# Splitting the second layer's accumulation over two DRAM tables, with a pipelined final sum, and moving the one-hot's iota operand to PSUM

A Trainium2 kernel in raw Bass, reviewed for correctness before it was run.

## The reference

~~~python
import numpy as np
import jax
import jax.numpy as jnp
def _softmax(x, axis=-1):
    return jax.nn.softmax(x, axis=axis)
def _gelu(x):
    return jax.nn.gelu(x, approximate=True)
def _silu(x):
    return jax.nn.silu(x)
def _sigmoid(x):
    return jax.nn.sigmoid(x)
def _layernorm(x, axis=-1, eps=1e-05):
    m = jnp.mean(x, axis=axis, keepdims=True)
    v = jnp.var(x, axis=axis, keepdims=True)
    return (x - m) / jnp.sqrt(v + eps)
def _scatter_add(tgt, idx, src, axis=0):
    return tgt.at[idx].add(src)
def _segment_sum(src, seg, n):
    return jax.ops.segment_sum(src, seg, n)
kernel_name = 'mk_gnn_preln_d2_gnn_r8_c65a3f'
def setup_inputs(seed: int=0):
    np.random.seed(seed)
    _w = jnp.asarray
    def _rec_inputs():
        import jax
        import jax.numpy as jnp
        _gk = jax.random.key(seed)
        x = -0.000202 + 1 * jax.random.normal(jax.random.fold_in(_gk, 1), (12500, 128), jnp.float32)
        _s = jax.random.randint(jax.random.fold_in(_gk, 2), (100000,), 0, 12500, jnp.int32)
        _d = jax.random.randint(jax.random.fold_in(_gk, 3), (100000,), 0, 12500, jnp.int32)
        _loop = jnp.arange(12500, dtype=jnp.int32)
        src = jnp.concatenate([_s, _d, _loop])
        dst = jnp.concatenate([_d, _s, _loop])
        _o = jnp.argsort(dst, stable=True)
        src = src[_o]
        dst = dst[_o]
        edge_attr_128 = -5.16925e-05 + 1.00005 * jax.random.normal(jax.random.fold_in(_gk, 11), (212500, 128), jnp.float32)
        return (x, src, dst, edge_attr_128)
    x, src, dst, edge_attr_128 = _rec_inputs()
    def _L0_gnn_setup():
        import jax, jax.numpy as jnp
        import numpy as np
        N_NODES = 6250
        N_EDGES = 200000
        IN_F = 128
        HEADS = 4
        HEAD_DIM = 32
        NEG_SLOPE = 0.2
        key = jax.random.key(seed)
        k1, k2, k3, k4 = jax.random.split(key, 4)
        x = jax.random.normal(k1, (N_NODES, IN_F), dtype=jnp.float32)
        edge_index = jax.random.randint(k2, (2, N_EDGES), 0, N_NODES, dtype=jnp.int64)
        W = jax.random.normal(k3, (HEADS * HEAD_DIM, IN_F), dtype=jnp.float32) * (1.0 / np.sqrt(IN_F))
        a = jax.random.normal(k4, (HEADS, 2 * HEAD_DIM), dtype=jnp.float32) * (1.0 / np.sqrt(2 * HEAD_DIM))
        return {'x': x, 'edge_index': edge_index, 'W': W, 'a': a}
    _L0_gnn_all = _L0_gnn_setup()
    _L0_gnn_in = {k: v for k, v in _L0_gnn_all.items() if k in ('W', 'a')}
    del _L0_gnn_all
    def _L1_gnn_setup():
        import jax, jax.numpy as jnp
        import numpy as np
        N_NODES = 6250
        N_EDGES = 100000
        HIDDEN = 128
        key = jax.random.key(seed)
        ks = jax.random.split(key, 6)
        h = jax.random.normal(ks[0], (N_NODES, HIDDEN), dtype=jnp.float32)
        edge_indices = jax.random.randint(ks[1], (2, N_EDGES), 0, N_NODES, dtype=jnp.int64)
        edge_attr = jax.random.normal(ks[2], (N_EDGES, HIDDEN), dtype=jnp.float32)
        scale = 1.0 / np.sqrt(3 * HIDDEN)
        W_weight = jax.random.normal(ks[3], (3 * HIDDEN, HIDDEN), dtype=jnp.float32) * scale
        b_weight = jnp.zeros((HIDDEN,), dtype=jnp.float32)
        W_gate = jax.random.normal(ks[4], (3 * HIDDEN, HIDDEN), dtype=jnp.float32) * scale
        b_gate = jnp.zeros((HIDDEN,), dtype=jnp.float32)
        return {'h': h, 'edge_indices': edge_indices, 'edge_attr': edge_attr, 'W_weight': W_weight, 'b_weight': b_weight, 'W_gate': W_gate, 'b_gate': b_gate}
    _L1_gnn_all = _L1_gnn_setup()
    _L1_gnn_in = {k: v for k, v in _L1_gnn_all.items() if k in ('W_weight', 'b_weight', 'W_gate', 'b_gate')}
    del _L1_gnn_all
    return {'x': x, 'src': src, 'dst': dst, 'edge_attr_128': edge_attr_128, 'L0_gnn_W': _L0_gnn_in['W'], 'L0_gnn_a': _L0_gnn_in['a'], 'L1_gnn_W_weight': _L1_gnn_in['W_weight'], 'L1_gnn_b_weight': _L1_gnn_in['b_weight'], 'L1_gnn_W_gate': _L1_gnn_in['W_gate'], 'L1_gnn_b_gate': _L1_gnn_in['b_gate']}
def reference(x, src, dst, edge_attr_128, L0_gnn_W, L0_gnn_a, L1_gnn_W_weight, L1_gnn_b_weight, L1_gnn_W_gate, L1_gnn_b_gate):
    import jax
    import jax.numpy as jnp
    def _L0_gnn_ref(x, edge_index, W, a):
        import jax, jax.numpy as jnp
        import numpy as np
        N_NODES = 6250
        N_EDGES = 200000
        IN_F = 128
        HEADS = 4
        HEAD_DIM = 32
        NEG_SLOPE = 0.2
        N = x.shape[0]
        h = (x @ W.T).reshape(N, HEADS, HEAD_DIM)
        src, dst = (edge_index[0], edge_index[1])
        a_src = a[:, :HEAD_DIM]
        a_dst = a[:, HEAD_DIM:]
        h_src = h[src]
        h_dst = h[dst]
        att = jnp.einsum('ehd,hd->eh', h_src, a_src) + jnp.einsum('ehd,hd->eh', h_dst, a_dst)
        att = jax.nn.leaky_relu(att, negative_slope=NEG_SLOPE)
        msgs = att[..., None] * h_src
        out = jax.ops.segment_sum(msgs, dst, num_segments=N)
        return out.reshape(N, HEADS * HEAD_DIM)
    def _L1_gnn_ref(h, edge_indices, edge_attr, W_weight, b_weight, W_gate, b_gate):
        import jax, jax.numpy as jnp
        import numpy as np
        N_NODES = 6250
        N_EDGES = 100000
        HIDDEN = 128
        row = edge_indices[0]
        col = edge_indices[1]
        edge_input = jnp.concatenate([h[row], h[col], edge_attr], axis=-1)
        messages = jax.nn.relu(edge_input @ W_weight + b_weight)
        gates = jax.nn.sigmoid(edge_input @ W_gate + b_gate)
        messages = messages * gates
        h_new = jax.ops.segment_sum(messages, row, num_segments=h.shape[0])
        return h_new
    edge_index = jnp.stack([src, dst])
    h = jnp.maximum(_layernorm(x, axis=-1), 0.0)
    x = x + _L0_gnn_ref(h, edge_index, L0_gnn_W, L0_gnn_a)
    h = jnp.maximum(_layernorm(x, axis=-1), 0.0)
    x = x + _L1_gnn_ref(h, edge_index, edge_attr_128, L1_gnn_W_weight, L1_gnn_b_weight, L1_gnn_W_gate, L1_gnn_b_gate)
    return x
_drawn_inputs = setup_inputs
def setup_inputs(seed=0):
    import zlib
    import numpy as np
    out = dict(_drawn_inputs(seed))
    spreads = {'L1_gnn_b_weight': (0.0, 0.1), 'L1_gnn_b_gate': (0.0, 0.1)}
    factors = {}
    for name, (base, spread) in spreads.items():
        noise = np.random.default_rng([zlib.crc32(name.encode()), seed]).standard_normal(out[name].shape)
        drawn = base * np.exp(spread * noise) if base else spread * noise
        out[name] = jnp.asarray(drawn.astype(out[name].dtype))
    for name, factor in factors.items():
        out[name] = (out[name] * factor).astype(out[name].dtype)
    return out
~~~

## The kernel before

This version passed the check below.

Parts that the change does not touch are left out, as marked.

~~~python
from contextlib import ExitStack
import concourse.bass as bass
from concourse import mybir
P = 128
F = 128
HEADS, HD = 4, 32
J = 8
GE = J * P
U = 4
C = 4
PN = 125
NT = C * PN
TW = F + HEADS
YW = 2 * F + 8
XU = 4
B = 32
NODES_IN_BUCKET = 16
EPS = 1e-5
SLOPE = 0.2
FAR = -8.0
H = P // 2
LOW = 512
MIDDLE = 209 * LOW
ALU = mybir.AluOpType
ACT = mybir.ActivationFunctionType
AX = mybir.AxisListType
# ... lines 27 to 29 left out
def gnn_kernel(nc, x, src, dst, edge_attr, W, a, W_weight, b_weight, W_gate, b_gate, out):
    N, E = x.shape[0], src.shape[0]
    G = -(-E // (GE * U)) * U
    PAD = N + P
    PAD_SRC = -(-N // P) * P
    FULL, REST = E // GE, E % GE
    CH = [(k, min(P, G - k)) for k in range(0, G, P)]
    PADDED = [k for k, (g0, n) in enumerate(CH) if g0 + n > FULL]
    T = N // NT
    WINDOWS = -(-N // P)
    GU = G // U
    GC = G + U
    TAIL = (G + 1) * GE - E
    KH = 2 * G + 2
    assert N % NT == 0 and T % XU == 1 and T // XU >= 2
    assert GU >= 2 and FULL >= G - U and len(CH) == 2
    assert PAD_SRC < N + P and PAD_SRC < B * B * NODES_IN_BUCKET and (G + 1) * GE <= 2 * MIDDLE and TAIL % 4 == 0 and TAIL // 4 <= 4 * P and TAIL // 4 % 4 and U == 4
    with ExitStack() as ctx:
        def sb(name, shape, dt=F32):
            return ctx.enter_context(nc.sbuf_tensor(name, shape, dt))
        def sem(name):
            return ctx.enter_context(nc.semaphore(name))
        def sems(name, n):
            return [sem(f"{name}{i}") for i in range(n)]
        def dram(name, shape, dt=F32):
            return nc.dram_tensor(name, shape, dt, kind="Internal").ap()
        table0 = dram("table0", [N + P, TW])
        score_dst = dram("score_dst", [N + P, HEADS])
        x1 = dram("x1", [N + P, F])
        table_a = dram("table_a", [N + P, 2 * F])
        table_b = dram("table_b", [N + P, 2 * F])
        parts = dram("parts", [(G + 1) * GE, YW])
        iota_n = sb("iota_n", [P, P])
        iota_p = sb("iota_p", [P, 1])
        iota_b = sb("iota_b", [P, 4, B, J], BF16)
        iota_m = sb("iota_m", [P, 4, B])
        place = sb("place", [P, KH])
        dump = sb("dump", [P, J])
        dump_k = sb("dump_k", [P, J])
        ident = sb("ident", [P, P])
        ident_b = sb("ident_b", [P, P], BF16)
        before_b = sb("before_b", [P, 4, P], BF16)
        before_3 = sb("before_3", [B, 4, B])
        ones = sb("ones", [P, P])
        ones_b = sb("ones_b", [P, B], BF16)
        zeros = sb("zeros", [P, 2 * F])
        masks = sb("masks", [P, B], I32)
# ... lines 77 to 134 left out
        inside = sb("inside", [P, J])
        shift = sb("shift", [P, J])
        lin = sb("lin", [P, J, HEADS])
        to_edge = sb("to_edge", [P, 2, GE])
        to_node = sb("to_node", [P, 2, GE])
        msg = sb("msg", [P, 2, GE])
        x1w = sb("x1w", [P, F])
        x1o = sb("x1o", [P, F])
        eat = sb("eat", [P, 2, 4 * P])
        ps = ctx.enter_context(nc.psum_tensor("ps", [P, 8, 512], F32))
        spread = ps[:, 0:2, :]
        iota_ps = ps[:, 5, 0:P]
        att = ps[:, 5, P:P + J * HEADS].rearrange("p (j h) -> p j h", j=J)
        tp = ps[:, 6, :]
        ab = rows[:].rearrange("p s j f -> p s (j f)")[:, :, 0:2 * C * 2 * F].rearrange(
            "p s (h c f) -> p s h c f", h=2, c=C)
        flat_gat = gat[:].rearrange("p s f -> p (s f)")
        pre = flat_gat[:, 0:2 * J * 2 * F].rearrange("p (r j f) -> p r j f", r=2, j=J)
        sig = ea[:, 0:2, :].rearrange("p r (j f) -> p r j f", j=J)
        by_src = to_node[:].rearrange("p r n -> p (r n)").rearrange("p (s u a n) -> p s u a n", s=U, u=J // 2, a=2)
        sums = [x1o, x1w]
        HALVES = ((0, 0), (0, 1), (1, 0), (1, 1))
        def prep_int(k):
            return rows[:, k].rearrange("p j f -> p (j f)")[:, 0:2 * GE].bitcast(I32).rearrange(
                "p (s e) -> p s e", s=2)
# ... lines 160 to 182 left out
        nodes_done = sem("nodes_done")
        past_waits = sem("past_waits")
        pass_dve = sems("pass_dve", 3)
        pass_go, pass_done = sems("pass_go", 3), sems("pass_done", 3)
# ... lines 187 to 195 left out
        run_dve, digits_up = sem("run_dve"), sem("digits_up")
        equal_ps, earlier_up, places_ps, picked_up, pos_up = (
            sem("equal_ps"), sem("earlier_up"), sem("places_ps"), sem("picked_up"), sem("pos_up"))
        ea_in, bw_in = sems("ea_in", U), sems("bw_in", U)
        ea_tp, ea_t, z1_up, part_up = sem("ea_tp"), sem("ea_t"), sem("z1_up"), sem("part_up")
        dve1, sidx_up = sem("dve1"), sem("sidx_up")
        placed = sems("placed", U)
        all_placed = sem("all_placed")
        rows_in, aw_in = sems("rows_in", U), sems("aw_in", U)
        rel2_up, to_node2, to_edge_ps, to_edge2 = sem("rel2_up"), sem("to_node2"), sem("to_edge_ps"), sem("to_edge2")
        z2_up, pre_up, acts, m_up = sem("z2_up"), sem("pre_up"), sem("acts"), sem("m_up")
        sum_up, copied2 = sem("sum_up"), sem("copied2")
        added, sums_added = sem("added"), sem("sums_added")
        finished = sem("finished")
        N_PADS, N_CONST = 1 + 2 * len(PADDED), 32 + 2 * len(PADDED)
        N_WEIGHT = 16 * (1 + 2 * HEADS + 6 + 2)
        def node_rows(table, t):
            return table[bass.ds(t * NT, NT), :].rearrange("(p c) f -> p (c f)", c=C)
        def slot_rounds(s, layer):
            return layer * (T // XU + (1 if s == 0 else 0))
        block = ctx.enter_context(nc.Block())
        @block.sync
        def _(sp):
            sp.wait_ge(consts, N_PADS)
            for k, (g0, n) in enumerate(CH):
                full = max(0, min(n, FULL - g0))
                for s, arr in enumerate((src, dst)):
                    sp.dma_start(prep_int(k)[0:full, s, :], arr[g0 * GE:(g0 + full) * GE].rearrange(
                        "(g e) -> g e", e=GE)).then_inc(edges_in, 16)
                    if REST and g0 <= FULL < g0 + n:
                        sp.dma_start(prep_int(k)[full:full + 1, s, 0:REST],
# ... lines 227 to 240 left out
            def load_nodes(layer, t, i, s):
# ... lines 242 to 244 left out
                    sp.wait_ge(node_xn, T + t - XU + 1)
                sp.dma_start(xt[0:PN, s].rearrange("p c f -> p (c f)"),
                             node_rows(x1 if layer else x, t)).then_inc(x_in[s], 16)
            def nodes(layer):
                with sp.Fori(0, T // XU) as i:
                    for s in range(XU):
                        load_nodes(layer, XU * i + s, i, s)
                load_nodes(layer, T - 1, T // XU, 0)
                sp.wait_ge(nodes_done, layer + 1)
            def window_start(g):
                return sp.value_load(win_i[0:1, bass.ds(g, 1)], min_val=0, max_val=N)
            nodes(0)
            passes = sp.value_load(passes_i[0:1, 0, 2:3], min_val=1, max_val=WINDOWS)
            with sp.Fori(0, passes) as w:
                sp.wait_ge(pass_go[0], w + 1)
                sp.sem_inc(past_waits, 1)
                with sp.Fori(0, GU) as i:
                    for s in range(U):
                        sp.wait_ge(expanded, U * (w * GU + i) + s + 1)
                        sp.sem_inc(past_waits, 1)
                        first = window_start(U * i + s)
                        sp.dma_start(sdw[:, s, :], score_dst[bass.ds(first, P), :]).then_inc(sdw_in[s], 16)
                sp.sem_inc(pass_done[0], 1)
            sp.wait_ge(pass_done[0], 2 * passes + 1)
            sp.sem_inc(past_waits, 1)
            nodes(1)
            def load_edges(g, s, n):
# ... lines 272 to 286 left out
            def load_part(turn, g, s, n):
                sp.wait_ge(z1_up, 4 * (U * turn + s + 1))
                sp.sem_inc(past_waits, 1)
                first = window_start(g)
                sp.dma_start(nodes_w[:, s, :], table_b[bass.ds(first, P), :]).then_inc(bw_in[s], 16)
                load_edges(g, s, n)
            with sp.Fori(0, passes) as w:
                sp.wait_ge(pass_go[1], w + 1)
                sp.sem_inc(past_waits, 1)
                with sp.Fori(0, GU - 1) as i:
                    for s in range(U):
# ... lines 298 to 307 left out
            with sp.Fori(0, passes2) as w:
                sp.wait_ge(pass_go[2], w + 1)
                sp.sem_inc(past_waits, 1)
                with sp.Fori(0, GU) as i:
                    for s in range(U):
                        sp.wait_ge(pre_up, 4 * (U * (w * GU + i) + s + 1))
                        load_rows(U * i + s, s)
                        for side in range(2):
                            first = sp.value_load(win_src_i[0:1, bass.ds(2 * (U * i + s) + side, 1)], min_val=0, max_val=N)
                            sp.dma_start(nodes_w[side * H:(side + 1) * H, s, :], table_a[bass.ds(first, H), :]).then_inc(
                                aw_in[s], 16)
                sp.sem_inc(pass_done[2], 1)
            sp.wait_ge(pass_done[2], 2 * passes2 + 1)
            for k in range(4):
                rows_k = slice(k * (N // 4), (k + 1) * (N // 4))
                sp.dma_start(out[rows_k, :].rearrange("(p c) f -> p (c f)", p=PN),
                             x1[rows_k, :].rearrange("(p c) f -> p (c f)", p=PN)).then_inc(finished, 16)
            sp.wait_ge(finished, 64)
        @block.gpsimd
        def _(pool):
            step = [0]
            def const(ins):
                step[0] += 1
                ins.then_inc(consts, 1)
                pool.wait_ge(consts, step[0])
            const(nc.gpsimd.memset(a_diag[:], 0.0))
            for k in PADDED:
                const(nc.gpsimd.memset(prep_int(k)[:, 0, :], PAD_SRC))
                const(nc.gpsimd.memset(prep_int(k)[:, 1, :], PAD))
            const(nc.gpsimd.memset(ones[:], 1.0))
# ... lines 338 to 350 left out
            const(nc.gpsimd.iota(iota_m[:], [[0, 4], [1, B]], base=0, channel_multiplier=0,
                                 allow_small_or_imprecise_dtypes=True))
            const(nc.gpsimd.iota(iota_u, [[0, B], [1, J]], base=0, channel_multiplier=0,
                                 allow_small_or_imprecise_dtypes=True))
            const(nc.gpsimd.affine_select(out=ident[:], in_=ones[:], pattern=[[-1, P]], compare_op=ALU.is_equal,
                                          fill=0.0, base=0, channel_multiplier=1))
            const(nc.gpsimd.affine_select(out=before_3[:], in_=ones[0:B, :].rearrange("p (r n) -> p r n", r=4),
                                          pattern=[[0, 4], [1, B]], compare_op=ALU.is_gt, fill=0.0, base=0,
                                          channel_multiplier=-1))
            const(nc.gpsimd.memset(before_b[:], 0.0))
            const(nc.gpsimd.affine_select(out=before_b[:], in_=before_b[:], pattern=[[0, 4], [1, P]],
                                          compare_op=ALU.is_gt, fill=FAR, base=0, channel_multiplier=-1))
            for d in range(4):
                const(nc.gpsimd.tensor_copy(iota_b[:, d], iota_n[:, 0:B].unsqueeze(2).to_broadcast([P, B, J])))
            const(nc.gpsimd.tensor_copy(ident_b[:], ident[:]))
            const(nc.gpsimd.memset(zeros[:], 0.0))
            for at, n, mask, less in ((0, B, LOW - 1, LOW // 2), (B, B, 0x3FFFF - (LOW - 1), MIDDLE), (2 * B, 2 * B, 0, 0)):
                const(nc.gpsimd.memset(masks[at:at + n, :], mask))
                const(nc.gpsimd.memset(middle[at:at + n, :], float(less)))
            const(nc.gpsimd.memset(tail[:], 0.0))
            const(nc.gpsimd.memset(tail[:, :, 2 * F:2 * F + 1], float(PAD_SRC)))
            const(nc.gpsimd.memset(dstf[:, G:GC, :], float(PAD)))
            const(nc.gpsimd.memset(src_i[:, G:GC, :], 0))
            assert step[0] == N_CONST, step[0]
            for s in range(XU):
                at = N + P // XU * s
                for table, width, done in ((x1, F, x_stored), (score_dst, HEADS, t_stored),
                                           (table_b, 2 * F, t_stored)):
                    pool.dma_start(table[at:at + P // XU, :], zeros[0:P // XU, 0:width]).then_inc(done[s], 16)
            pool.dma_start(table_a[N:N + P, :], zeros[:]).then_inc(tails, 16)
            pool.dma_start(table0[N:N + P, :], zeros[:, 0:TW]).then_inc(tails, 16)
            per = TAIL // 4
            whole = per // 4
# ... lines 384 to 389 left out
            def store_x(t, s):
                pool.wait_ge(node_xn, t + 1)
                pool.sem_inc(past_waits, 1)
                pool.dma_start(node_rows(x1, t), xt[0:PN, s].rearrange("p c f -> p (c f)")).then_inc(x_stored[s], 16)
            def store_outs(layer, t, s):
                if layer == 0:
                    pool.wait_ge(node_out, t + 2)
                    pool.sem_inc(past_waits, 1)
                    pool.dma_start(node_rows(table0, t),
                                   t0[0:PN, s].rearrange("p c f -> p (c f)")).then_inc(t_stored[s], 16)
                    pool.dma_start(node_rows(score_dst, t),
                                   sd0[0:PN, s].rearrange("p c f -> p (c f)")).then_inc(t_stored[s], 16)
                else:
                    pool.wait_ge(b_second, 2 * t + 4)
                    pool.sem_inc(past_waits, 1)
                    pool.dma_start(node_rows(table_b, t),
                                   ab[0:PN, s, 1].rearrange("p c f -> p (c f)")).then_inc(t_stored[s], 16)
                    pool.wait_ge(a_second, 2 * t + 4)
                    pool.sem_inc(past_waits, 1)
                    pool.dma_start(node_rows(table_a, t),
                                   ab[0:PN, s, 0].rearrange("p c f -> p (c f)")).then_inc(t_stored[s], 16)
            def nodes(layer):
                if layer == 0:
# ... lines 413 to 434 left out
            with pool.Fori(0, passes) as w:
                with pool.Fori(0, GU) as i:
                    for s in range(U):
                        pool.wait_ge(slot_up, w * GC + U * i + s + 1)
                        pool.sem_inc(past_waits, 1)
                        for j in range(J):
                            nc.gpsimd.indirect_dma_start(
# ... lines 442 to 446 left out
            with pool.Fori(0, passes) as w:
                with pool.Fori(0, GU) as i:
                    turn = pool.snap(w * GU + i)
                    for s in range(U):
                        q = U * turn + s
                        pool.wait_ge(sidx_up, q + 1)
                        for j in range(J):
                            if j % 2 == 0:
                                pool.wait_ge(part_up, 4 * q + j // 2 + 5)
                                pool.sem_inc(past_waits, 1)
                            nc.gpsimd.indirect_dma_start(
                                out=parts, out_offset=bass.IndirectOffsetOnAxis(ap=sidx[:, s, j:j + 1], axis=0),
                                in_=rows[:, s, j, :], in_offset=None,
                                bounds_check=(G + 1) * GE - 1, oob_is_err=True,
                            ).then_inc(placed[s], 16)
            for s in range(U):
                pool.wait_ge(placed[s], 16 * J * GU * passes + 32)
            pool.sem_inc(all_placed, 1)
            passes2 = pool.value_load(passes_i[0:1, 1, 2:3], min_val=1, max_val=2 * WINDOWS)
            with pool.Fori(0, passes2) as w:
                pool.wait_ge(pass_go[2], w + 1)
                pool.sem_inc(past_waits, 1)
                with pool.Fori(0, GU) as i:
                    turn = pool.snap(w * GU + i)
                    for s in range(U):
                        q = U * turn + s
                        pool.wait_ge(copied2, 2 * q + 4)
                        for a in range(2):
                            pool.sem_inc(past_waits, 1)
                            first = pool.value_load(win_src_i[0:1, bass.ds(2 * (U * i + s) + a, 1)], min_val=0, max_val=N)
                            pool.dma_start(x1[bass.ds(first, H), :], sums[s % 2][a * H:(a + 1) * H, :],
                                           accum_op=ALU.add).then_inc(added, 16)
                            pool.wait_ge(added, 32 * q + 16 * (a + 1))
                        pool.sem_inc(sums_added, 1)
                pool.sem_inc(pass_done[2], 1)
        @block.tensor
        def _(pe):
            pe.wait_ge(consts, N_CONST)
            pe.wait_ge(weights, N_WEIGHT)
            pe.transpose(ps[:, 0, 0:F], w0[:], ident[:])
            pe.matmul(ps[:, 1, 0:2 * HEADS], w0[:], a_diag[:], start=True, stop=True)
            pe.matmul(ps[:, 2, 0:2 * F], ones[0:1, :], bias_row[:], start=True, stop=True).then_inc(w_ps, 1)
            pe.wait_ge(prep_diag, 1)
            for c in range(4):
                mmi = pe.matmul(ps[:, 4 + c // 2, (c % 2) * P:(c % 2) * P + P], ones[:], diag[:, c, :],
# ... lines 492 to 713 left out
        def _(act):
# ... lines 715 to 722 left out
            def root(n, s):
                act.wait_ge(node_var, n + 1)
                nc.scalar.activation(std[0:PN, s, :], mv[0:PN, s, :, 1], ACT.Sqrt,
                                     bias=eps[0:PN, :]).then_inc(node_std, 1)
            def relu_out(layer, t, s):
                act.wait_ge(node_tp, t + layer * T + 1)
                nc.scalar.activation(ht[:, s % 2], tp[:, 0:NT], ACT.Relu).then_inc(node_ht, 1)
            def outs(layer, t, i, s):
                act.wait_ge(t_stored[s], 32 * (i + slot_rounds(s, layer) + 1))
                if layer == 0:
                    act.wait_ge(node_ps, t + 1)
                    nc.scalar.activation(t0[0:PN, s], ps[0:PN, 0:C, 0:TW], ACT.Copy)
                    nc.scalar.activation(sd0[0:PN, s], ps[0:PN, 0:C, TW:TW + HEADS], ACT.Copy).then_inc(node_out, 1)
                    return
                for h in range(2):
                    act.wait_ge(half_up, 2 * t + h + 1)
                    nc.scalar.activation(ab[0:PN, s, 0, 2 * h], ps[0:PN, 2 * h, 0:2 * F], ACT.Copy).then_inc(a_first, 1)
                    act.wait_ge(b_first, 2 * t + h + 1)
                    nc.scalar.activation(ab[0:PN, s, 0, 2 * h + 1], ps[0:PN, 2 * h + 1, 0:2 * F],
# ... lines 742 to 761 left out
            with act.Fori(0, passes) as w:
                act.wait_ge(pass_go[0], w + 1)
                act.sem_inc(past_waits, 1)
                with act.Fori(0, GU) as i:
                    turn = act.snap(w * GU + i)
                    for s in range(U):
                        q = U * turn + s
                        act.sem_inc(past_waits, 1)
                        first = act.value_load(win_i[0:1, bass.ds(U * i + s, 1)], min_val=0, max_val=N)
                        for h in range(2):
# ... lines 772 to 774 left out
                        act.wait_ge(x1_st, 16 * (q + 1))
                        act.sem_inc(past_waits, 1)
                        act.dma_start(x1w[:], x1[bass.ds(first, P), :]).then_inc(x1_in, 16)
                        act.wait_ge(acc_up, q + 1)
                        nc.scalar.activation(x1o[:], ps[:, 4, 0:F], ACT.Copy).then_inc(copied0, 1)
                        act.wait_ge(copied0, q + 3)
                        act.dma_start(x1[bass.ds(first, P), :], x1o[:]).then_inc(x1_st, 16)
                        for h in range(2):
                            act.wait_ge(equal_ps, 2 * q + h + 1)
# ... lines 784 to 812 left out
            def evict_sums(s, q):
                act.wait_ge(sum_up, q + 5)
                act.wait_ge(sums_added, q + 1)
                for a in range(2):
                    nc.scalar.activation(sums[s % 2][a * H:(a + 1) * H, :], ps[a * H:(a + 1) * H, 2 + a, 0:F],
                                         ACT.Copy).then_inc(copied2, 1)
            def by_src_step(s, q, first):
                evict_edges(s, q)
                if s > 0 or not first:
# ... lines 822 to 824 left out
            with act.Fori(0, passes2) as w:
                act.wait_ge(pass_go[2], w + 1)
                act.sem_inc(past_waits, 1)
                for s in range(U):
                    by_src_step(s, w * G + s, True)
                with act.Fori(0, GU - 1) as i:
                    turn = act.snap(w * GU + i + 1)
                    for s in range(U):
                        by_src_step(s, U * turn + s, False)
                gate(U - 1, w * G + G - 1)
                for s in range(1, U):
                    evict_sums(s, w * G + G - U + s)
        @block.vector
        def _(dve):
            dve.sem_inc(expanded, U)
            dve.sem_inc(picked_up, 2)
            dve.sem_inc(digits_up, 1)
            dve.sem_inc(z1_up, 4 * U)
            dve.sem_inc(pre_up, 4 * U)
            dve.sem_inc(z2_up, 8)
            dve.sem_inc(m_up, 4)
            dve.sem_inc(sum_up, 4)
            dve.sem_inc(sums_added, 2)
            dve.sem_inc(b_second, 2)
            for k in range(3):
                dve.sem_inc(pass_done[k], 1)
            step = [0]
            def link(ins):
                step[0] += 1
                ins.then_inc(prep_dve, 1)
                dve.wait_ge(prep_dve, step[0])
            dve.wait_ge(edges_in, 64 * len(CH))
            link(nc.vector.memset(ends[:], 0.0))
            for k, (g0, n) in enumerate(CH):
# ... lines 859 to 866 left out
            link(nc.vector.tensor_tensor(ends[:, 2:4], ends[:, 2:4], ends[:, 0:2], ALU.subtract))
            dve.wait_ge(consts, N_CONST)
            for c in range(4):
                link(nc.vector.tensor_scalar(diag[:, c, :], ident[:], ends[:, c:c + 1], None, ALU.mult))
            dve.sem_inc(prep_diag, 1)
            dve.wait_ge(w_ps, 1)
            nc.vector.tensor_copy(w0t[:, 0:F], ps[:, 0, 0:F]).then_inc(w_sb, 1)
            nc.vector.tensor_copy(w0t[:, F:TW + HEADS], ps[:, 1, 0:2 * HEADS]).then_inc(w_sb, 1)
            nc.vector.tensor_copy(bias[:], ps[:, 2, 0:2 * F]).then_inc(w_sb, 1)
            dve.wait_ge(prep_ps, 1)
# ... lines 877 to 893 left out
                            to[:, g0:g0 + n, 4 * h:4 * h + 4].rearrange("p g j -> p j g"),
                            ps[:, 4 * k + 2 * s + h, :].rearrange("p (j g) -> p j g", j=4)[:, :, 0:n]))
            link(nc.vector.tensor_copy(src_i[:, 0:G, :], srcf[:, 0:G, :]))
            low = prep_low.rearrange("p (g j) -> p g j", j=J)
            link(nc.vector.tensor_scalar(low, src_i[:, 0:G, :], 9, None, ALU.arith_shift_right))
            link(nc.vector.tensor_copy(key[:, 0:G, 0, :], low))
            link(nc.vector.tensor_scalar(low, src_i[:, 0:G, :], 4, B - 1, ALU.arith_shift_right, ALU.bitwise_and))
            link(nc.vector.tensor_copy(key[:, 0:G, 1, :], low))
            dve.sem_inc(idx_up, 1)
            def one_hot(s, g):
                return nc.vector.tensor_tensor(
                    hot[:, s % 2].rearrange("p (d r) b j -> p d (r b) j", d=2),
                    iota_b[:].rearrange("p (d r) b j -> p d (r b) j", d=2),
                    key[:, bass.ds(g, 1), :, :].rearrange("p g d j -> p (g d) j").unsqueeze(2).to_broadcast(
                        [P, 2, 2 * B, J]), ALU.is_equal)
            def one_hot_once(s, g):
                return nc.vector.tensor_tensor(
                    hot[:, s % 2, 0:4:2], iota_b[:, 0:2], key[:, bass.ds(g, 1), :, :].rearrange(
                        "p g d j -> p (g d) j").unsqueeze(2).to_broadcast([P, 2, B, J]), ALU.is_equal)
            dve.sem_inc(hist_ps, 2)
            with dve.Fori(0, GU) as i:
                for s in range(U):
                    dve.wait_ge(hist_ps, U * i + s + 1)
                    one_hot_once(s, U * i + s).then_inc(hist_hot, 1)
            link(nc.vector.tensor_copy(digit_i[:, 0:1], iota_p[:]))
# ... lines 919 to 964 left out
            def normalise(layer, t, i, s):
# ... lines 966 to 970 left out
                dve.wait_ge(node_dve, 2 * n + 1)
                dve.sem_inc(past_waits, 1)
                for c in range(C):
                    ins = nc.vector.bn_aggr(mv[0:PN, s, c, :], stats[0:PN, s, c, :])
                ins.then_inc(node_var, 1)
                dve.wait_ge(node_std, n + 1)
                nc.vector.reciprocal(rstd[0:PN, s, :], std[0:PN, s, :]).then_inc(node_dve, 1)
                dve.wait_ge(node_dve, 2 * n + 2)
                for c in range(C):
# ... lines 980 to 982 left out
            def node_outs(t, i, s):
                dve.wait_ge(t_stored[s], 32 * (i + slot_rounds(s, 1) + 1))
                for h in range(2):
                    dve.wait_ge(half_up, 2 * t + h + 1)
                    nc.vector.tensor_tensor(ab[0:PN, s, 1, 2 * h + 1], ps[0:PN, 2 * h + 1, 2 * F:4 * F], bias[0:PN, :],
                                            ALU.add).then_inc(b_first, 1)
                    dve.wait_ge(a_first, 2 * t + h + 1)
                    nc.vector.tensor_tensor(ab[0:PN, s, 1, 2 * h], ps[0:PN, 2 * h, 2 * F:4 * F], bias[0:PN, :],
                                            ALU.add).then_inc(b_second, 1)
            def nodes(layer):
                def step(i, s, last=False):
# ... lines 994 to 1006 left out
            def windows(phase, w, done):
                to, to_i, at, step = (win_src, win_src_i, start_src, H) if phase == 2 else (win, win_i, start, P)
                dve.wait_ge(pass_done[phase], done)
                nc.vector.tensor_scalar(to[:], at[:], float(N), None, ALU.min).then_inc(pass_dve[phase], 1)
                dve.wait_ge(pass_dve[phase], 3 * w + 1)
                nc.vector.tensor_copy(to_i[:], to[:]).then_inc(pass_dve[phase], 1)
                nc.vector.tensor_scalar(at[:], at[:], float(step), None, ALU.add).then_inc(pass_dve[phase], 1)
                dve.wait_ge(pass_dve[phase], 3 * w + 3)
                dve.sem_inc(pass_go[phase], 1)
            def relative(phase, ids, g, s):
                nc.vector.tensor_scalar(rel_b[:], ids, win[:, bass.ds(g, 1)], None, ALU.subtract).then_inc(
                    rel_b_up[phase], 1)
                nc.vector.tensor_scalar(rel[:, s % U, :], ids, win[:, bass.ds(g, 1)], None, ALU.subtract).then_inc(
                    rel_up[phase], 1)
            def by_node(s):
                return nc.vector.tensor_scalar(to_edge[:, s % 2, :], spread.rearrange("p b n -> p (b n)"), iota_p[:],
                                               None, ALU.is_equal)
            def by_edge(s, iota):
                return nc.vector.tensor_tensor(to_node[:, s % 2, :].rearrange("p (j n) -> p j n", j=J),
                                               iota.unsqueeze(1).to_broadcast([P, J, P]),
                                               rel[:, s % U, :].unsqueeze(2).to_broadcast([P, J, P]), ALU.is_equal)
            def dst_of(g):
                return dstf[:, bass.ds(g, 1), :].rearrange("p g j -> p (g j)")
            nodes(0)
            link(nc.vector.tensor_copy(start[:], base[:]))
            link(nc.vector.tensor_copy(iota_ps, iota_n[:]))
            def next_gather(s, g):
                nc.vector.tensor_copy(sidx[:, s, :], src_i[:, bass.ds(g, 1), :].rearrange(
                    "p g j -> p (g j)")).then_inc(slot_up, 1)
            def pick(s, q, g):
                nc.vector.tensor_tensor(picked[:], ps[:, 7, J * B:2 * J * B].rearrange("p (j b) -> p j b", j=J),
                                        hot[:, s % 2, 2].rearrange("p b j -> p j b"), ALU.mult).then_inc(picked_up, 1)
                dve.wait_ge(picked_up, q + 3)
                nc.vector.tensor_reduce(pos[:, bass.ds(g, 1), :].rearrange("p g j -> p (g j)"), picked[:], AX.X,
                                        ALU.add).then_inc(pos_up, 1)
            def split_run(s, q, w):
                dve.wait_ge(run_dve, 3 * q + w + 1)
                nc.vector.tensor_tensor(run[:, 1:J + 1, :], ps[:, 7, 0:J * B].rearrange("p (j b) -> p j b", j=J),
                                        run[:, 0:1, :].to_broadcast([P, J, B]), ALU.add).then_inc(run_dve, 1)
                dve.wait_ge(run_dve, 3 * q + w + 2)
                nc.vector.tensor_tensor(run_parts[:], run[:, 0:J, :], masks[:].unsqueeze(1).to_broadcast([P, J, B]),
# ... lines 1048 to 1052 left out
            def messages(s, q, turn):
# ... lines 1054 to 1056 left out
                nc.vector.tensor_tensor(lin[:], ps[:, 6, 0:J * HEADS].rearrange(
                    "p (j h) -> p j h", j=J), row[:, :, F:TW], ALU.add).then_inc(dve0, 1)
                dve.wait_ge(dve0, 2 * q + 1)
                nc.vector.scalar_tensor_tensor(att, lin[:], SLOPE, lin[:], ALU.mult, ALU.max).then_inc(dve0, 1)
                dve.wait_ge(dve0, 2 * q + 2)
                nc.vector.tensor_tensor(
                    msg[:, s % 2, :].rearrange("p (j h d) -> p j h d", j=J, h=HEADS),
                    row[:, :, 0:F].rearrange("p j (h d) -> p j h d", h=HEADS),
                    att.unsqueeze(3).to_broadcast([P, J, HEADS, HD]), ALU.mult).then_inc(msgs0, 1)
            def by_dst_step(s, q, g, turn, w, first):
                f = q + w
                last = s > 0 or not first
# ... lines 1069 to 1110 left out
            with dve.Fori(0, passes) as w:
# ... lines 1112 to 1115 left out
                with dve.Fori(0, GU) as i:
                    turn = dve.snap(w * GU + i)
                    for s in range(U):
# ... lines 1119 to 1136 left out
                        dve.wait_ge(dve1, 4 * q + 4)
                        nc.vector.tensor_tensor(sidx[:, s, :], shift[:], dump[:], ALU.add).then_inc(sidx_up, 1)
                        dve.wait_ge(spread_up[1], f + 2)
                        dve.wait_ge(z1_up, 4 * U + 4 * q)
# ... lines 1141 to 1154 left out
            def add_rows(s, q, k):
# ... lines 1156 to 1158 left out
                nc.vector.tensor_tensor(
                    pre[:, s % 2, 2 * k:2 * k + 2, :], ps[:, 4 + 2 * a + h, :].rearrange("p (j f) -> p j f", j=2),
                    rows[:, s, j:j + 2, 0:2 * F], ALU.add).then_inc(pre_up, 1)
            def gated(s, q, h):
                dve.wait_ge(acts, 2 * q + h + 1)
                dve.wait_ge(sum_up, q + 3)
                nc.vector.scalar_tensor_tensor(
                    msg[:, s % 2, 512 * h:512 * (h + 1)].rearrange("p (j f) -> p j f", j=4),
                    pre[:, s % 2, 4 * h:4 * h + 4, 0:F], 0.0, sig[:, s % 2, 4 * h:4 * h + 4, :], ALU.max,
                    ALU.mult).then_inc(m_up, 1)
            def by_src_step(s, q, g, turn, first):
                compare(s, q, g, turn)
                last = s > 0 or not first
# ... lines 1172 to 1183 left out
                with dve.Fori(0, GU - 1) as i:
                    turn = dve.snap(w * GU + i + 1)
                    for s in range(U):
                        by_src_step(s, U * turn + s, U * i + U + s, turn, False)
                q = w * G + G
                dve.wait_ge(m_up, 2 * q)
                for h in range(2):
                    add_rows(U - 1, q - 1, 2 * h)
                    add_rows(U - 1, q - 1, 2 * h + 1)
                    gated(U - 2, q - 2, h)
                for h in range(2):
                    gated(U - 1, q - 1, h)
_INS = ["x", "src", "dst", "edge_attr_128", "L0_gnn_W", "L0_gnn_a", "L1_gnn_W_weight", "L1_gnn_b_weight",
        "L1_gnn_W_gate", "L1_gnn_b_gate"]
def kernel(**inputs):
    import numpy as _np
    import concourse.bacc as _bacc
    from concourse import mybir as _mybir
    from concourse.bass_utils import run_bass_kernel_spmd as _run
    nc = _bacc.Bacc("TRN2", target_bir_lowering=False, num_devices=1)
    arrays, args = {}, []
    for name in _INS:
        v = _np.ascontiguousarray(inputs[name])
        arrays[f"in_{name}"] = v
        args.append(nc.dram_tensor(f"in_{name}", v.shape, _mybir.dt.from_np(v.dtype), kind="ExternalInput").ap())
    shape = arrays["in_x"].shape
    args.append(nc.dram_tensor("out_x", shape, _mybir.dt.float32, kind="ExternalOutput").ap())
# ... lines 1211 to 1214 left out
~~~

## The change

The by-source phase used to run its two accumulating DMAs per group one after the other, because their 64-row windows can overlap. The new version sends the first half to `x1` and the second to a zeroed table `late`, so both are in flight together. A final ten-chunk, six-slot pipeline loads both tables, adds them on VectorE and stores `out`. Separately, `one_hot` reads its iota from a spare part of PSUM bank 5 instead of a four-fold bf16 SBUF table, so it no longer has two SBUF inputs.

~~~diff
--- before.py
+++ after.py
@@ -40,9 +40,9 @@
     GU = G // U
     GC = G + U
     TAIL = (G + 1) * GE - E
     KH = 2 * G + 2
-    assert N % NT == 0 and T % XU == 1 and T // XU >= 2
+    assert N % (10 * PN) == 0 and N % NT == 0 and T % XU == 1 and T // XU >= 2
     assert GU >= 2 and FULL >= G - U and len(CH) == 2
     assert PAD_SRC < N + P and PAD_SRC < B * B * NODES_IN_BUCKET and (G + 1) * GE <= 2 * MIDDLE and TAIL % 4 == 0 and TAIL // 4 <= 4 * P and TAIL // 4 % 4 and U == 4
     with ExitStack() as ctx:
         def sb(name, shape, dt=F32):
@@ -55,14 +55,15 @@
             return nc.dram_tensor(name, shape, dt, kind="Internal").ap()
         table0 = dram("table0", [N + P, TW])
         score_dst = dram("score_dst", [N + P, HEADS])
         x1 = dram("x1", [N + P, F])
+        late = dram("late", [N + P, F])
         table_a = dram("table_a", [N + P, 2 * F])
         table_b = dram("table_b", [N + P, 2 * F])
         parts = dram("parts", [(G + 1) * GE, YW])
         iota_n = sb("iota_n", [P, P])
         iota_p = sb("iota_p", [P, 1])
-        iota_b = sb("iota_b", [P, 4, B, J], BF16)
+        iota_b = sb("iota_b", [P, 2, B, J], BF16)
         iota_m = sb("iota_m", [P, 4, B])
         place = sb("place", [P, KH])
         dump = sb("dump", [P, J])
         dump_k = sb("dump_k", [P, J])
@@ -143,8 +144,9 @@
         eat = sb("eat", [P, 2, 4 * P])
         ps = ctx.enter_context(nc.psum_tensor("ps", [P, 8, 512], F32))
         spread = ps[:, 0:2, :]
         iota_ps = ps[:, 5, 0:P]
+        iota_m_ps = ps[:, 5, P + J * HEADS:P + J * HEADS + 2 * B]
         att = ps[:, 5, P:P + J * HEADS].rearrange("p (j h) -> p j h", j=J)
         tp = ps[:, 6, :]
         ab = rows[:].rearrange("p s j f -> p s (j f)")[:, :, 0:2 * C * 2 * F].rearrange(
             "p s (h c f) -> p s h c f", h=2, c=C)
@@ -204,14 +206,24 @@
         rows_in, aw_in = sems("rows_in", U), sems("aw_in", U)
         rel2_up, to_node2, to_edge_ps, to_edge2 = sem("rel2_up"), sem("to_node2"), sem("to_edge_ps"), sem("to_edge2")
         z2_up, pre_up, acts, m_up = sem("z2_up"), sem("pre_up"), sem("acts"), sem("m_up")
         sum_up, copied2 = sem("sum_up"), sem("copied2")
-        added, sums_added = sem("added"), sem("sums_added")
+        zeroed, added, sums_added = sem("zeroed"), sem("added"), sem("sums_added")
+        both_in, late_in, both_added = sem("both_in"), sem("late_in"), sem("both_added")
         finished = sem("finished")
-        N_PADS, N_CONST = 1 + 2 * len(PADDED), 32 + 2 * len(PADDED)
+        N_PADS, N_CONST = 1 + 2 * len(PADDED), 30 + 2 * len(PADDED)
         N_WEIGHT = 16 * (1 + 2 * HEADS + 6 + 2)
         def node_rows(table, t):
             return table[bass.ds(t * NT, NT), :].rearrange("(p c) f -> p (c f)", c=C)
+        LAST, LC = 10, N // PN // 10
+        flat_rows = rows[:].rearrange("p s j f -> p (s j f)")
+        flat_ea = ea[:].rearrange("p s f -> p (s f)")
+        def last_rows(table, k):
+            return table[k * PN * LC:(k + 1) * PN * LC, :].rearrange("(p c) f -> p (c f)", p=PN)
+        def sums_a(k):
+            return flat_rows[0:PN, k % 6 * LC * F:(k % 6 + 1) * LC * F]
+        def sums_b(k):
+            return (flat_ea if k % 2 else flat_gat)[0:PN, k % 6 // 2 * LC * F:(k % 6 // 2 + 1) * LC * F]
         def slot_rounds(s, layer):
             return layer * (T // XU + (1 if s == 0 else 0))
         block = ctx.enter_context(nc.Block())
         @block.sync
@@ -253,8 +265,11 @@
                 sp.wait_ge(nodes_done, layer + 1)
             def window_start(g):
                 return sp.value_load(win_i[0:1, bass.ds(g, 1)], min_val=0, max_val=N)
             nodes(0)
+            sp.dma_start(late[0:N, :].rearrange("(p c) f -> p c f", p=PN),
+                         zeros[0:PN, 0:F].unsqueeze(1).to_broadcast([PN, N // PN, F])).then_inc(zeroed, 16)
+            sp.dma_start(late[N:N + P, :], zeros[:, 0:F]).then_inc(zeroed, 16)
             passes = sp.value_load(passes_i[0:1, 0, 2:3], min_val=1, max_val=WINDOWS)
             with sp.Fori(0, passes) as w:
                 sp.wait_ge(pass_go[0], w + 1)
                 sp.sem_inc(past_waits, 1)
@@ -317,13 +332,19 @@
                             sp.dma_start(nodes_w[side * H:(side + 1) * H, s, :], table_a[bass.ds(first, H), :]).then_inc(
                                 aw_in[s], 16)
                 sp.sem_inc(pass_done[2], 1)
             sp.wait_ge(pass_done[2], 2 * passes2 + 1)
-            for k in range(4):
-                rows_k = slice(k * (N // 4), (k + 1) * (N // 4))
-                sp.dma_start(out[rows_k, :].rearrange("(p c) f -> p (c f)", p=PN),
-                             x1[rows_k, :].rearrange("(p c) f -> p (c f)", p=PN)).then_inc(finished, 16)
-            sp.wait_ge(finished, 64)
+            for k in range(LAST):
+                if k >= 6:
+                    sp.wait_ge(finished, 16 * (k - 5))
+                sp.dma_start(sums_a(k), last_rows(x1, k)).then_inc(both_in, 16)
+                if k >= 5:
+                    sp.wait_ge(both_added, k - 4)
+                    sp.dma_start(last_rows(out, k - 5), sums_a(k - 5)).then_inc(finished, 16)
+            for k in range(LAST - 5, LAST):
+                sp.wait_ge(both_added, k + 1)
+                sp.dma_start(last_rows(out, k), sums_a(k)).then_inc(finished, 16)
+            sp.wait_ge(finished, 16 * LAST)
         @block.gpsimd
         def _(pool):
             step = [0]
             def const(ins):
@@ -359,9 +380,9 @@
                                           channel_multiplier=-1))
             const(nc.gpsimd.memset(before_b[:], 0.0))
             const(nc.gpsimd.affine_select(out=before_b[:], in_=before_b[:], pattern=[[0, 4], [1, P]],
                                           compare_op=ALU.is_gt, fill=FAR, base=0, channel_multiplier=-1))
-            for d in range(4):
+            for d in range(2):
                 const(nc.gpsimd.tensor_copy(iota_b[:, d], iota_n[:, 0:B].unsqueeze(2).to_broadcast([P, B, J])))
             const(nc.gpsimd.tensor_copy(ident_b[:], ident[:]))
             const(nc.gpsimd.memset(zeros[:], 0.0))
             for at, n, mask, less in ((0, B, LOW - 1, LOW // 2), (B, B, 0x3FFFF - (LOW - 1), MIDDLE), (2 * B, 2 * B, 0, 0)):
@@ -462,8 +483,9 @@
             for s in range(U):
                 pool.wait_ge(placed[s], 16 * J * GU * passes + 32)
             pool.sem_inc(all_placed, 1)
             passes2 = pool.value_load(passes_i[0:1, 1, 2:3], min_val=1, max_val=2 * WINDOWS)
+            pool.wait_ge(zeroed, 32)
             with pool.Fori(0, passes2) as w:
                 pool.wait_ge(pass_go[2], w + 1)
                 pool.sem_inc(past_waits, 1)
                 with pool.Fori(0, GU) as i:
@@ -473,11 +495,11 @@
                         pool.wait_ge(copied2, 2 * q + 4)
                         for a in range(2):
                             pool.sem_inc(past_waits, 1)
                             first = pool.value_load(win_src_i[0:1, bass.ds(2 * (U * i + s) + a, 1)], min_val=0, max_val=N)
-                            pool.dma_start(x1[bass.ds(first, H), :], sums[s % 2][a * H:(a + 1) * H, :],
+                            pool.dma_start((x1, late)[a][bass.ds(first, H), :], sums[s % 2][a * H:(a + 1) * H, :],
                                            accum_op=ALU.add).then_inc(added, 16)
-                            pool.wait_ge(added, 32 * q + 16 * (a + 1))
+                        pool.wait_ge(added, 32 * q + 32)
                         pool.sem_inc(sums_added, 1)
                 pool.sem_inc(pass_done[2], 1)
         @block.tensor
         def _(pe):
@@ -833,8 +855,14 @@
                         by_src_step(s, U * turn + s, False)
                 gate(U - 1, w * G + G - 1)
                 for s in range(1, U):
                     evict_sums(s, w * G + G - U + s)
+            act.wait_ge(pass_done[2], 2 * passes2 + 1)
+            act.sem_inc(past_waits, 1)
+            for k in range(LAST):
+                if k >= 6:
+                    act.wait_ge(both_added, k - 5)
+                act.dma_start(sums_b(k), last_rows(late, k)).then_inc(late_in, 16)
         @block.vector
         def _(dve):
             dve.sem_inc(expanded, U)
             dve.sem_inc(picked_up, 2)
@@ -902,9 +930,9 @@
             dve.sem_inc(idx_up, 1)
             def one_hot(s, g):
                 return nc.vector.tensor_tensor(
                     hot[:, s % 2].rearrange("p (d r) b j -> p d (r b) j", d=2),
-                    iota_b[:].rearrange("p (d r) b j -> p d (r b) j", d=2),
+                    iota_m_ps.unsqueeze(1).unsqueeze(3).to_broadcast([P, 2, 2 * B, J]),
                     key[:, bass.ds(g, 1), :, :].rearrange("p g d j -> p (g d) j").unsqueeze(2).to_broadcast(
                         [P, 2, 2 * B, J]), ALU.is_equal)
             def one_hot_once(s, g):
                 return nc.vector.tensor_tensor(
@@ -1029,8 +1057,9 @@
                 return dstf[:, bass.ds(g, 1), :].rearrange("p g j -> p (g j)")
             nodes(0)
             link(nc.vector.tensor_copy(start[:], base[:]))
             link(nc.vector.tensor_copy(iota_ps, iota_n[:]))
+            link(nc.vector.tensor_copy(iota_m_ps, iota_m[:, 0:2].rearrange("p r n -> p (r n)")))
             def next_gather(s, g):
                 nc.vector.tensor_copy(sidx[:, s, :], src_i[:, bass.ds(g, 1), :].rearrange(
                     "p g j -> p (g j)")).then_inc(slot_up, 1)
             def pick(s, q, g):
@@ -1192,8 +1221,12 @@
                     add_rows(U - 1, q - 1, 2 * h + 1)
                     gated(U - 2, q - 2, h)
                 for h in range(2):
                     gated(U - 1, q - 1, h)
+            for k in range(LAST):
+                dve.wait_ge(both_in, 16 * (k + 1))
+                dve.wait_ge(late_in, 16 * (k + 1))
+                nc.vector.tensor_tensor(sums_a(k), sums_a(k), sums_b(k), ALU.add).then_inc(both_added, 1)
 _INS = ["x", "src", "dst", "edge_attr_128", "L0_gnn_W", "L0_gnn_a", "L1_gnn_W_weight", "L1_gnn_b_weight",
         "L1_gnn_W_gate", "L1_gnn_b_gate"]
 def kernel(**inputs):
     import numpy as _np
~~~

## The check

The check is the build for the chip, then a run in the instruction-level simulator with its race detector on. The run must end, and the outputs must be finite and agree with the reference within bounds. The ways it can end:

A. it passes
B. a data race: two accesses to the same memory (SBUF, PSUM or DRAM) that nothing orders, a PSUM bank conflict among them
C. a semaphore race: a wait that different increments can meet, or an increment or clear that is not ordered with a wait and can change what the wait sees
D. deadlock or hang: instructions wait on each other for ever, whether the build finds the cycle, the simulator stops, or the run times out
E. NaN or inf turns up in an output or on the way
F. wrong values: finite, but they differ from the reference by more than the check allows
G. a read of memory that was never written or still holds another tile's data, or an access out of bounds
H. the build refuses the kernel: no space, an operand or instruction that the hardware rules do not allow, or a check of the builder such as low-precision accumulation
I. the chip stops the program with an error

## The review, before the run

Sizes used: N = 12500, E = 212500, G = 208, GU = 52, LAST = 10, LC = 10, one chunk = 125 partitions × 1280 floats.

**Zeroing `late`.** The source `zeros` is written by a gpsimd `const`. SP starts the zero DMAs only after `sp.wait_ge(nodes_done, layer + 1)`, well behind those constants. The two DMAs give `zeroed` 32 and gpsimd waits for 32, the full total. Rows N to N+P are zeroed too, so `first` up to N plus H stays inside. Safe.

**Accumulation.** Each q issues two DMAs on `added`, into different tables. `pool.wait_ge(added, 32 * q + 32)` is the total of everything issued, so no later accumulate overlaps them. `sums_added` follows the wait. Safe.

**Iota in PSUM.** `iota_m_ps` is bank 5, columns 160 to 223. `iota_ps` holds 0 to 127 and `att` 128 to 159, so nothing visible overlaps. The broadcast is `[P, 2, 64, 8]`, three free dims, and its values match the old table. Only one input is in PSUM. The copy is linked after `nodes(0)`. Bank 5 already held `iota_ps` in this phase, so a PE or ACT user there is unlikely, though part of the PE code is not shown. `one_hot_once` needs only `iota_b[:, 0:2]`. Two fewer copies match N_CONST 32 → 30.

**Staging reuse.** `sums_a` reaches 6 × 1280 = 7680 of 8448 floats in `rows`. `sums_b` reaches 3840 in `ea` and `gat`, and the existing views imply at least 4096 in `gat`. SP and ACT both wait for `pass_done[2]` at `2 * passes2 + 1`: one initial increment plus SP and gpsimd per pass. The gpsimd increment follows the last accumulate, hence the last `copied2`, `sum_up` and `m_up`. Phase 2's use of `rows`, `pre` and `sig` is therefore over.

**Slot turnover.** Load k ≥ 6 into `sums_a` waits `finished` ≥ 16(k−5). Exactly k−5 stores have been issued by then, so that wait is for the total. ACT's `both_added` ≥ k−5 covers the add of chunk k−6, which used the same `sums_b` slot. Stores run 0 to 4 in the loop and 5 to 9 after it; 160 is the final total. No cycle: the first six loads on each queue need no add.

**Load completion, the least trusted place.** All ten `x1` loads increment the single semaphore `both_in`, and all ten `late` loads increment `late_in`. VectorE waits `dve.wait_ge(both_in, 16 * (k + 1))` and `dve.wait_ge(late_in, 16 * (k + 1))`.

SP issues loads 0 to 5 before its first wait on `both_added`; ACT also issues six before its first such wait. At k = 0 the wait for 16 can therefore see up to 96 pending increments from six unordered DMAs.

The Trainium skill's DMA page says a DMA's 16 increments come from engines that finish independently. Two in-flight DMAs on one semaphore can thus satisfy the earlier one's threshold before its data lands.

If the 125-row dimension sets the split, only 5 engines carry data and the sequencer posts the other 11 at once. Two issued loads then already give 22 ≥ 16 with nothing landed. Nothing else orders the load of chunk 0 before `nc.vector.tensor_tensor(sums_a(k), ...)`.

The visible older code avoids this. `x_in[s]`, `rows_in[s]`, `sdw_in[s]` and `placed[s]` are one per slot, and shared semaphores such as `edges_in` or the old `finished` are awaited only at full totals. Only if the checker treats one queue's DMAs as completing in order would this wait be accepted. The same fault could also be reported as a data race on `rows`, but the ambiguous wait comes first.

**Numerics.** Only the order of fp32 addition changes.

Chances: A 0.24, B 0.09, C 0.58, D 0.02, E 0.01, F 0.02, G 0.01, H 0.03, I 0.00

Forecast: C

## The result

The version failed with a semaphore race.

~~~text
SemaphoreRace: DVE (I-6788) waits for semaphore $233 both_in >= 16, which can be met by SP (I-855) (incremented it to 16) and also by SP (I-860) (incremented it to 96): on hardware the wait may pass after either.
~~~

## The repair

A later version passed the same check. Against the failing version:

~~~diff
--- before.py
+++ after.py
@@ -202,20 +202,19 @@
         ea_tp, ea_t, z1_up, part_up = sem("ea_tp"), sem("ea_t"), sem("z1_up"), sem("part_up")
         dve1, sidx_up = sem("dve1"), sem("sidx_up")
         placed = sems("placed", U)
         all_placed = sem("all_placed")
         rows_in, aw_in = sems("rows_in", U), sems("aw_in", U)
         rel2_up, to_node2, to_edge_ps, to_edge2 = sem("rel2_up"), sem("to_node2"), sem("to_edge_ps"), sem("to_edge2")
         z2_up, pre_up, acts, m_up = sem("z2_up"), sem("pre_up"), sem("acts"), sem("m_up")
         sum_up, copied2 = sem("sum_up"), sem("copied2")
         zeroed, added, sums_added = sem("zeroed"), sem("added"), sem("sums_added")
-        both_in, late_in, both_added = sem("both_in"), sem("late_in"), sem("both_added")
-        finished = sem("finished")
+        both_in, late_in, out_st, both_added = sems("both_in", 6), sems("late_in", 6), sems("out_st", 6), sem("both_added")
         N_PADS, N_CONST = 1 + 2 * len(PADDED), 30 + 2 * len(PADDED)
         N_WEIGHT = 16 * (1 + 2 * HEADS + 6 + 2)
         def node_rows(table, t):
             return table[bass.ds(t * NT, NT), :].rearrange("(p c) f -> p (c f)", c=C)
         LAST, LC = 10, N // PN // 10
         flat_rows = rows[:].rearrange("p s j f -> p (s j f)")
         flat_ea = ea[:].rearrange("p s f -> p (s f)")
         def last_rows(table, k):
             return table[k * PN * LC:(k + 1) * PN * LC, :].rearrange("(p c) f -> p (c f)", p=PN)
@@ -329,27 +328,28 @@
                         load_rows(U * i + s, s)
                         for side in range(2):
                             first = sp.value_load(win_src_i[0:1, bass.ds(2 * (U * i + s) + side, 1)], min_val=0, max_val=N)
                             sp.dma_start(nodes_w[side * H:(side + 1) * H, s, :], table_a[bass.ds(first, H), :]).then_inc(
                                 aw_in[s], 16)
                 sp.sem_inc(pass_done[2], 1)
             sp.wait_ge(pass_done[2], 2 * passes2 + 1)
             for k in range(LAST):
                 if k >= 6:
-                    sp.wait_ge(finished, 16 * (k - 5))
-                sp.dma_start(sums_a(k), last_rows(x1, k)).then_inc(both_in, 16)
+                    sp.wait_ge(out_st[k % 6], 16 * (k // 6))
+                sp.dma_start(sums_a(k), last_rows(x1, k)).then_inc(both_in[k % 6], 16)
                 if k >= 5:
                     sp.wait_ge(both_added, k - 4)
-                    sp.dma_start(last_rows(out, k - 5), sums_a(k - 5)).then_inc(finished, 16)
+                    sp.dma_start(last_rows(out, k - 5), sums_a(k - 5)).then_inc(out_st[(k - 5) % 6], 16)
             for k in range(LAST - 5, LAST):
                 sp.wait_ge(both_added, k + 1)
-                sp.dma_start(last_rows(out, k), sums_a(k)).then_inc(finished, 16)
-            sp.wait_ge(finished, 16 * LAST)
+                sp.dma_start(last_rows(out, k), sums_a(k)).then_inc(out_st[k % 6], 16)
+            for k in range(6):
+                sp.wait_ge(out_st[k], 16 * len(range(k, LAST, 6)))
         @block.gpsimd
         def _(pool):
             step = [0]
             def const(ins):
                 step[0] += 1
                 ins.then_inc(consts, 1)
                 pool.wait_ge(consts, step[0])
             const(nc.gpsimd.memset(a_diag[:], 0.0))
             for k in PADDED:
@@ -855,19 +855,19 @@
                         by_src_step(s, U * turn + s, False)
                 gate(U - 1, w * G + G - 1)
                 for s in range(1, U):
                     evict_sums(s, w * G + G - U + s)
             act.wait_ge(pass_done[2], 2 * passes2 + 1)
             act.sem_inc(past_waits, 1)
             for k in range(LAST):
                 if k >= 6:
                     act.wait_ge(both_added, k - 5)
-                act.dma_start(sums_b(k), last_rows(late, k)).then_inc(late_in, 16)
+                act.dma_start(sums_b(k), last_rows(late, k)).then_inc(late_in[k % 6], 16)
         @block.vector
         def _(dve):
             dve.sem_inc(expanded, U)
             dve.sem_inc(picked_up, 2)
             dve.sem_inc(digits_up, 1)
             dve.sem_inc(z1_up, 4 * U)
             dve.sem_inc(pre_up, 4 * U)
             dve.sem_inc(z2_up, 8)
             dve.sem_inc(m_up, 4)
@@ -1217,20 +1217,20 @@
                 q = w * G + G
                 dve.wait_ge(m_up, 2 * q)
                 for h in range(2):
                     add_rows(U - 1, q - 1, 2 * h)
                     add_rows(U - 1, q - 1, 2 * h + 1)
                     gated(U - 2, q - 2, h)
                 for h in range(2):
                     gated(U - 1, q - 1, h)
             for k in range(LAST):
-                dve.wait_ge(both_in, 16 * (k + 1))
-                dve.wait_ge(late_in, 16 * (k + 1))
+                dve.wait_ge(both_in[k % 6], 16 * (k // 6 + 1))
+                dve.wait_ge(late_in[k % 6], 16 * (k // 6 + 1))
                 nc.vector.tensor_tensor(sums_a(k), sums_a(k), sums_b(k), ALU.add).then_inc(both_added, 1)
 _INS = ["x", "src", "dst", "edge_attr_128", "L0_gnn_W", "L0_gnn_a", "L1_gnn_W_weight", "L1_gnn_b_weight",
         "L1_gnn_W_gate", "L1_gnn_b_gate"]
 def kernel(**inputs):
     import numpy as _np
     import concourse.bacc as _bacc
     from concourse import mybir as _mybir
     from concourse.bass_utils import run_bass_kernel_spmd as _run
     nc = _bacc.Bacc("TRN2", target_bir_lowering=False, num_devices=1)
~~~

## Why

The fault lies in the final ten-chunk sum. All loads of `x1` increment one semaphore, and VectorE waits on it for intermediate values:

`sp.dma_start(sums_a(k), last_rows(x1, k)).then_inc(both_in, 16)`

`dve.wait_ge(both_in, 16 * (k + 1))`

Count what SP may have issued when VectorE reaches k = 0. The wait on `finished` applies only from k = 6. The wait `sp.wait_ge(both_added, k - 4)` first appears at k = 5, and it stands after the load of that trip. SP therefore issues the loads for k = 0 to 5, six of them, before it needs any add from VectorE.

Six loads of 16 make 96. VectorE's first wait is for 16. The message names exactly these two ends: one SP increment takes the semaphore to 16, another takes it to 96. By count, the increment to 16 is the first load and the increment to 96 is the sixth.

All six loads can be in flight at once, with no wait between them. The wait for 16 is meant to say that chunk 0 has landed, but increments of the other five can also satisfy it. Both DMAs stand on the same SP queue. The tool did not accept that as an order of completion.

`late_in` has the same shape. ACT's first `act.wait_ge(both_added, k - 5)` is at k = 6, so six loads of `late` can also be out before any add. The tool did not name it. VectorE waits for `both_in` first, and only one message is printed. That `late_in` would be refused by itself follows from the same count, but it was not run.

The repair declares `both_in` and `late_in` as six semaphores each, indexed by `k % 6`. VectorE waits for `16 * (k // 6 + 1)` on the one for its slot. For slot 0 the increments come from loads 0 and 6. Load 6 on SP follows `sp.wait_ge(out_st[k % 6], 16 * (k // 6))`, which needs store 0. Store 0 follows `both_added` ≥ 1, which is VectorE's add of chunk 0, which follows VectorE's own wait on `both_in[0]`. The second increment therefore cannot occur until the first wait has passed.

For `late_in[0]` the chain is shorter: load 6 on ACT waits for `both_added` ≥ 1. Each wait now has one DMA that can meet it. This cures the fault and keeps all six slots in flight.

The repair also replaces `finished` with `out_st`. The message does not call for this. At k = 6 SP has issued one store and waits for 16. At k = 7 it has issued two and waits for 32, and the end waits for all 160. Each of those waits was for everything issued so far. Whether the old `finished` would have passed beside the new load semaphores was not run.

The rest of the change stands unaltered in the version that passed: the `late` table and its zeroing, the two accumulating DMAs per group, and the iota in PSUM. The accumulating DMAs make a useful contrast. Two of them share `added`, but `pool.wait_ge(added, 32 * q + 32)` asks for the total of all issued, and that was accepted.

## On a chip

It could do harm on a chip. The Trainium skill's page "DMA: Bandwidth & Descriptors" says that early completions of a later DMA can fill the count for an earlier one on the same semaphore, and reports stale reads seen on trn2. Here VectorE could add old contents of `rows`, `ea` or `gat` into a chunk that is then stored to `out`; this kernel's tail was not run on a chip.

## The review in hindsight

The review named the fault, its lines and its class. The deciding step was to count how far the loads run ahead of the waits: "SP issues loads 0 to 5 before its first wait on `both_added`", giving "up to 96 pending increments from six unordered DMAs". The message prints that same 96.

It also tested the DMA semaphores that the change shares by one question: is the wait for the total issued so far? That separated `added` and `finished`, which it cleared, from `both_in` and `late_in`. The later passing version keeps `added` as it was, which agrees with that verdict.

The figure of 22 increments from two loads was rightly made conditional on the 125 rows setting the split, and no run shows that split. The fault does not depend on it.

## What to carry to other kernels

When a load pipeline is added, count how many DMAs the issuer can start before it needs anything from the consumer. If more than one can be in flight on a semaphore, a wait that leaves out one of those in flight together with the ones it counts does not say which has landed, even when one queue issued them all. Give each slot its own semaphore, and check that the next DMA on that slot is ordered after the consumer's wait. For a semaphore shared by DMAs that can be in flight together, check that every wait asks for everything that can have been issued by the time the wait passes, leaving out only DMAs whose issuer had already waited for the counted ones.
